# A change to a kernel

A Trainium2 kernel in raw Bass. Each change is traced through the code before it is run; then its result is given, and at the end why.

## The inputs

From the reference program:

~~~python
kernel_name = 'mk_adaln_ffn_d2_seqx_r4_0f5260'
~~~

The reference program's inputs, by name, type and shape:

~~~text
x: float32 [32, 64, 512]
cond_2048: float32 [32, 512]
L0_cond_coupling: float32 [512, 512]
L0_cond_bias: float32 [512]
L0_ffn_w1: float32 [2048, 512]
L0_ffn_w2: float32 [512, 2048]
L1_cond_W_emb: float32 [512, 1024]
L1_cond_b_emb: float32 [1024]
L1_cond_g_norm: float32 [512]
L1_cond_W_qkv: float32 [512, 1536]
L1_cond_g_q: float32 [32]
L1_cond_g_k: float32 [32]
L1_cond_W_out: float32 [512, 512]
L1_ffn_weight: bfloat16 [512, 512]
L1_ffn_bias: bfloat16 [512]
~~~

## The kernel

This version passes the check below. Parts that the changes do not touch are left out, as marked.

~~~python
import concourse.bass as bass
from concourse import mybir
from contextlib import ExitStack
def linear_terms(h, eps, beta, rates):
    def add(*terms):
        out = {}
        for k, d in terms:
            for name, v in d.items():
                out[name] = out.get(name, 0.0) + k * v
        return out
    q = [{"q": 1.0}] + [{f"z{s}": rates[s - 2]} for s in (2, 3, 4)]
    p = [{"p": 1.0}]
    for s in range(3):
        step = rates[s] * eps
        p.append(add((1.0, p[0]), (step, q[s]), (-step * beta, p[s])))
    p_next = add((-1 / 3, p[0]), (1 / 3, p[1]), (2 / 3, p[2]), (1 / 3, p[3]),
                 (rates[3] * eps, q[3]), (-rates[3] * eps * beta, p[3]))
    rest1 = add((-1.0, p[0]))
    rest2 = add((1 / rates[1], q[0]), (-1.0, p[1]))
    rest3 = add((1 / rates[2], q[0]), (-1.0, p[2]))
    rest4 = add((-1 / 3, q[0]), (1 / 3, q[1]), (2 / 3, q[2]), (-rates[3], p[3]))
    return rest1, rest2, rest3, rest4, p_next
def reservoir_ffn_attention_kernel(nc, x, cond, cond_T, coupling_T, bias, w1_T, w2_T, W_emb, b_emb, g_norm,
                                   W_qkv, g_q, g_k, W_out, wf_T, bf, out):
    f32, bf16, f8 = mybir.dt.float32, mybir.dt.bfloat16, mybir.dt.float8e4
    ALU, ACT, AX = mybir.AluOpType, mybir.ActivationFunctionType, mybir.AxisListType.X
    B, T, N = x.shape
    F = w1_T.shape[1]
    P = 128
    J = P // B
    NJ = N // J
    KC = N // P
    FC = F // P
    TS = P // B
    G = T // TS
    STAGES = 4
    SLOTS = TS * STAGES
    D = g_q.shape[0]
    HEADS = N // D
    HR = P // D
    PAIRS = B // 2
    BLOCKS = PAIRS // 4
    H, EPSILON, ALPHA, BETA, CLAMP = 0.01, 0.08, 0.7, 0.8, 20.0
    SHIFT = ALPHA / BETA
    RATE = [H / 2, H / 2, H, H / 6]
    LIN1, LIN2, LIN3, LIN4, PNEXT = linear_terms(H, EPSILON, BETA, RATE)
    LIFT = [1 + 1 / RATE[0], 1.0, 1.0, 1 + 1 / (3 * RATE[3])]
    IN_SCALE = [1.0, RATE[0], RATE[1], RATE[2]]
    ROUND = 12582912.0
    CONSTS = 7
    PIECES, PIECE = 8, KC * F // 8
    SUMS = 4
    x1_dram = nc.dram_tensor("x1_dram", [B, T, N], f32, kind="Internal").ap()
    v_dram = nc.dram_tensor("v_dram", [B, T, N], f32, kind="Internal").ap()
    ctx = ExitStack()
    with ctx:
        def sb(name, shape, dt=f32):
            return ctx.enter_context(nc.sbuf_tensor(name, shape, dt))
        def sem(name):
            return ctx.enter_context(nc.semaphore(name))
        W_c = sb("W_c", [P, KC, N])
        big = sb("big", [P, 16384])
        QT = big[:, 0:8192].rearrange("p (c b t) -> p c b t", c=KC, b=B)
        KT = big[:, 8192:16384].rearrange("p (c b t) -> p c b t", c=KC, b=B)
# ... lines 65 to 71 left out
        W_emb_raw = W_x[:, :, :].rearrange("p c n -> p (c n)")[:, 0:KC * 2 * N].rearrange("p (c n) -> p c n", c=KC)
        W_o = W_c
        wf_raw = sb("wf_raw", [P, KC, N], bf16)
        wf_q = sb("wf_q", [P, KC, N], f8)
        bf_all = sb("bf_all", [P, N], bf16)
        ident, ident_b = sb("ident", [P, P]), sb("ident_b", [P, P], bf16)
        ones = sb("ones", [P, P])
        round_c, unround_c = sb("round_c", [P, 1]), sb("unround_c", [P, 1])
# ... lines 80 to 84 left out
        def carve(words):
            taken[0] += words
            return arena[:, taken[0] - words:taken[0]]
# ... lines 88 to 129 left out
        PT = at_rest[:, 0:1024].rearrange("p (g t) -> p g t", t=P)
# ... lines 131 to 137 left out
        VD = D + 1
        v_ones = sb("v_ones", [P, 2, 2 * 2 * HR, VD])
        row_max, row_recip = sb("row_max", [P, HEADS]), sb("row_recip", [P, 2, HEADS // 2])
        PS = ctx.enter_context(nc.psum_tensor("PS", [P, 8, 512], f32))
        ic = PS[:, 0, 0:NJ]
        HALF = NJ // 2
# ... lines 144 to 148 left out
        names = """ld_coupling ld_state ld_p ld_bias ld_w1 ld_w2 ld_emb ld_cond ld_bemb ld_gnorm ld_wqkv ld_gains
# ... lines 150 to 158 left out
            qk_squared qk_sumsq qk_var qk_rms qk_normed qkT_ps qkT_done v_ready
            qk_loaded0 qk_loaded1 v_loaded0 v_loaded1 ones_ready v_ones_ready logits_ready max_ready shifted exp_ready PT_ps PT_ready o_ps recip_ready
            o_ready oT_ps oT_done wout_ps y_done ymax_step ymax_ps y_factor yq_ready_dve yq_ready_act f_ps f_bf f_bias f_done
            x1_loaded stored passed""".split()
        S = {n: sem(n) for n in names}
        def at(n, level, per, c):
            return n * per + (c - level * per)
        def wait(eng, name, value):
            if isinstance(value, int) and value <= 0:
                return
            eng.wait_ge(S[name], value)
        def hold(eng, *pairs):
            for name, value in pairs:
                wait(eng, name, value)
            eng.sem_inc(S["passed"], 1)
        block = ctx.enter_context(nc.Block())
        def run_groups(eng, group):
            for n in range(3):
                group(n, n)
            with eng.Fori(3, G - 1) as i:
                group(i, 3)
            for n in range(G - 1, G + 3):
                group(n, n)
        def run_pairs(eng, block_of_pairs):
            block_of_pairs(0, 0)
            with eng.Fori(1, BLOCKS - 1) as i:
                block_of_pairs(i, 1)
            block_of_pairs(BLOCKS - 1, BLOCKS - 1)
        def parts(kind):
            return kind < G, kind == G - 1, 1 <= kind <= G, 2 <= kind <= G + 1, 3 <= kind <= G + 2
        def step_of(n, t):
            return n * TS + t
        def slot_of(n, s):
            return n * SLOTS + s
        def halves_of(n, s):
            return n * (2 * SLOTS) + 2 * s
        def half(h):
            return slice(HALF * h, HALF * h + HALF)
        def load_qk(sp, a, m):
            for w, src in enumerate((QT, KT)):
                sp.dma_start(qk_pair[m][:, w, :, :].rearrange("p c (b t) -> p c b t", b=2),
                             src[:, :, bass.ds(a * 2, 2), :]).then_inc(S[f"qk_loaded{m}"], 16)
        def load_v(sp, a, m):
            for e in range(2):
                for b in range(2):
                    sp.dma_start(v_pair[m][T * e:T * e + T, b, :, :],
                                 v_dram[bass.ds(a * 2 + b, 1), :, :].rearrange(
                                     "o t (c e f) -> (o t) c e f", e=2, f=P)[:, :, e, :]
                                 ).then_inc(S[f"v_loaded{m}"], 16)
# ... lines 208 to 210 left out
        def _(sp):
# ... lines 212 to 216 left out
            def load_drive(n):
                if not (isinstance(n, int) and n == 0):
                    hold(sp, ("drive_ready", step_of(n, 0)))
                for j in range(J):
                    sp.dma_start(drive_raw[B * j:B * j + B, :, :],
                                 x[:, bass.ds(n * TS, TS), NJ * j:NJ * j + NJ]).then_inc(S["drive_loaded"], 16)
# ... lines 223 to 230 left out
            sp.dma_start(wf_raw[:, :, :], wf_T.rearrange("(c p) n -> p c n", p=P)).then_inc(S["ld_wf"], 16)
            for r in range(HR):
                sp.dma_start(gain_q[D * r:D * r + D, :], g_q.unsqueeze(1)).then_inc(S["ld_gains"], 16)
                sp.dma_start(gain_k[D * r:D * r + D, :], g_k.unsqueeze(1)).then_inc(S["ld_gains"], 16)
# ... lines 235 to 242 left out
            def group(n, kind):
                rec, last, up, down, att = parts(kind)
                if rec and not last and kind > 0:
                    load_drive(n + 1)
                if kind == G:
                    wait(sp, "ic_ready", G * SLOTS)
                    sp.dma_start(W_o[:, :, :], W_out.rearrange("(c p) n -> p c n", p=P)).then_inc(S["ld_wout"], 16)
                if down:
                    hold(sp, ("x1_ready", at(n, 2, 1, 0)))
                    for t in range(TS):
                        sp.dma_start(x_tok[B * t:B * t + B, :],
                                     x[:, bass.ds(n * TS + (t - 2 * TS), 1), :].rearrange("b t d -> (b t) d")
                                     ).then_inc(S["x_loaded"], 16)
                def gather(t):
                    hold(sp, ("q_clipped", step_of(n, t + 1)))
                    for j in range(J):
                        sp.dma_start(q_tok[B * t:B * t + B, NJ * j:NJ * j + NJ],
                                     q_ring[B * j:B * j + B, t, :]).then_inc(S["q_gathered"], 16)
                if rec:
                    hold(sp, ("q_rounded", at(n, 1, 1, 1)), ("q_absmax", at(n, 1, 1, 1)))
                    gather(0)
                if down:
                    hold(sp, ("x1_ready", at(n, 2, 1, 1)))
                    for t in range(TS):
                        sp.dma_start(x1_dram[:, bass.ds(n * TS + (t - 2 * TS), 1), :].rearrange("b t d -> (b t) d"),
# ... lines 268 to 274 left out
                if att:
                    hold(sp, ("v_ready", at(n, 3, 1, 1)))
                    for t in range(TS):
                        sp.dma_start(v_dram[:, bass.ds(n * TS + (t - 3 * TS), 1), :].rearrange("b t d -> (b t) d"),
# ... lines 279 to 287 left out
            with sp.Fori(0, PAIRS // 2 - 1) as i:
                for m in range(2):
                    hold(sp, ("logits_ready", i * 2 + (m + 1)))
                    load_qk(sp, i * 2 + (m + 2), m)
                    hold(sp, ("v_ones_ready", i * 2 + (m + 1)))
                    load_v(sp, i * 2 + (m + 2), m)
            sp.wait_ge(S["x1_stored"], 16 * TS * G)
            for m in range(2):
                sp.wait_ge(S[f"qk_loaded{m}"], 32 * (PAIRS // 2))
            for part in range(2):
                tiles = slice(part * PAIRS // 2, (part + 1) * PAIRS // 2)
                sp.dma_start(x1_all[:, tiles, :], x1_rows[tiles, :, :].rearrange("a p n -> p a n")
                             ).then_inc(S["x1_loaded"], 16)
            with sp.Fori(0, PAIRS // 2) as i:
                hold(sp, ("f_done", i * 2 + 2))
                sp.dma_start(out_rows[bass.ds(i * 2, 2), :, :].rearrange("a p n -> p a n"),
                             x1_all[:, bass.ds(i * 2, 2), :]).then_inc(S["stored"], 16)
            sp.wait_ge(S["stored"], 16 * (PAIRS // 2))
        @block.gpsimd
        def _(pool):
            nc.gpsimd.memset(ident[:, :], 0.0).then_inc(S["consts_zero"], 1)
            nc.gpsimd.memset(ident_b[:, :], 0.0).then_inc(S["consts_zero"], 1)
            nc.gpsimd.memset(ones[:, :], 1.0).then_inc(S["consts_ready"], 1)
# ... lines 311 to 315 left out
            pool.wait_ge(S["consts_zero"], 2)
            for m in (ident, ident_b):
                nc.gpsimd.affine_select(out=m[:, :], in_=m[:, :], compare_op=ALU.not_equal, fill=1.0, base=0,
                                        pattern=[[-1, P]], channel_multiplier=1).then_inc(S["consts_ready"], 1)
# ... lines 320 to 323 left out
            def add_bias(t):
                nc.gpsimd.tensor_tensor(drive[:, t, :], drive_raw[:, t, :], bias_N[:, :], ALU.add
                                        ).then_inc(S["drive_ready"], 1)
# ... lines 327 to 329 left out
            def scales(name, k, sumsq, mx, width, mean, base):
                nc.gpsimd.tensor_scalar(k[0], sumsq, 1e-24, 1.0 / width, ALU.max, ALU.mult).then_inc(S[name], 1)
                wait(pool, name, base + 1)
                nc.gpsimd.tensor_tensor(k[1], k[0], minus_half[:, 0:1], ALU.pow).then_inc(S[name], 1)
                hold(pool, (name, base + 2))
                nc.gpsimd.tensor_scalar(k[2], mx, k[1], 1e-5, ALU.mult, ALU.max).then_inc(S[name], 1)
                wait(pool, name, base + 3)
                nc.gpsimd.tensor_tensor(k[3], k[2], minus_one[:, :], ALU.pow).then_inc(S[name], 1)
                nc.gpsimd.tensor_scalar(k[5], k[2], 1.0 / 127, mean, ALU.mult, ALU.mult).then_inc(S[name], 1)
                hold(pool, (name, base + 4))
                nc.gpsimd.tensor_scalar(k[4], k[3], 127.0, k[1], ALU.mult, ALU.mult).then_inc(S[name], 1)
            OPS = 15
            def group(n, kind):
                rec, last, up, down, att = parts(kind)
                for s in range(SLOTS):
                    t, stage = divmod(s, STAGES)
                    q = q_ring[:, (t - 1) % TS, :]
                    done = n * (OPS * TS) + t * OPS
                    def op(ins):
                        ins.then_inc(S["pool_rec"], 1)
                    def times(dst, src, k):
                        op(nc.gpsimd.tensor_scalar(dst[:, :], src, float(k), 0.0, ALU.mult, ALU.add))
                    def plus(dst, a, b):
                        return nc.gpsimd.tensor_tensor(dst[:, :], a[:, :], b[:, :], ALU.add)
                    def factor_x1():
                        hold(pool, ("x1_sumsq", at(n, 2, 1, 1)))
                        nc.gpsimd.tensor_scalar(var_x, ss_x, 1.0 / N, 1e-6, ALU.mult, ALU.add).then_inc(S["x1_var"], 1)
                        wait(pool, "x1_var", at(n, 2, 1, 1))
                        wait(pool, "x2_scaled", at(n, 2, 1, 0))
                        nc.gpsimd.tensor_tensor(rms_x, var_x, minus_half[:, 0:1], ALU.pow).then_inc(S["x1_rms"], 1)
                    if rec and stage == 0:
                        if kind == 0 and s == 0:
                            pool.wait_ge(S["ld_state"], 16 * J)
                        hold(pool, ("q_clipped", step_of(n, t)), ("p_ready", step_of(n, t + 1)), ("drive_ready", step_of(n, t + 1)),
                             ("p_a_ready", step_of(n, t)))
                        times(pl[0], p_st[:, :], LIN3["p"])
# ... lines 366 to 372 left out
                        if down and s == 8:
                            factor_x1()
                        hold(pool, ("lin3a_ready", step_of(n, t + 1)))
                        times(pl[1], q, LIN4["q"])
                        wait(pool, "pool_rec", done + 5)
                        op(plus(pl[2], pl[3], pl[0]))
                        wait(pool, "pool_rec", done + 7)
                        op(plus(pl[3], pl[2], pl[1]))
                    if down and not rec and s == 8:
                        factor_x1()
                    if rec and stage == 1:
                        hold(pool, ("state_ready", halves_of(n, s)))
                        times(pl[0], z[2][:, :], LIN4["z2"])
                        times(pl[4], p_st[:, :], PNEXT["p"])
# ... lines 387 to 391 left out
                        op(plus(pl[4], pl[4], pl[1]))
                        hold(pool, ("lin4a_ready", step_of(n, t + 1)), ("pool_rec", done + 13))
                        op(plus(pl[2], pl[4], pl[2]))
                    if rec and stage == 2:
                        hold(pool, ("state_ready", halves_of(n, s)))
                        times(pl[3], z[3][:, :], PNEXT["z3"])
                        wait(pool, "pool_rec", done + 15)
                        plus(p_a, pl[2], pl[3]).then_inc(S["p_a_ready"], 1)
                    if up and s == 3:
                        hold(pool, ("q_sumsq", at(n, 1, 1, 1)), ("q_absmax", at(n, 1, 1, 1)),
                             ("gelu_done", at(n, 1, 4, 0)), ("q_rounded", at(n, 1, 1, 0)))
                        scales("q_scale", k_q, ss_q, mx_q, N, wmean[:, 0:1], at(n, 1, 6, 0))
                    if up and s == 14:
                        hold(pool, ("h_total", at(n, 1, 2, 2)), ("h_rounded", at(n, 1, 4, 0)), ("x1_ready", at(n, 1, 1, 0)))
                        scales("h_scale", k_h, sst_h, mxt_h, F, wmean[:, 1:2], at(n, 1, 6, 0))
                    if rec and not last and stage == 2:
                        hold(pool, ("drive_loaded", n * (16 * J) + 32 * J), ("v2_ready", step_of(n, t + 1)),
                             ("pool_rec", done + 4))
                        add_bias(t)
                    if att and s in (7, 11):
                        w = 0 if s == 7 else 1
                        hs = slice(HEADS * w, HEADS * w + HEADS)
                        hold(pool, ("qk_sumsq", at(n, 3, 2, w + 1)))
                        nc.gpsimd.tensor_scalar(var_qk[:, hs], ss_qk[:, hs], 1.0 / D, 1e-6, ALU.mult,
                                                ALU.add).then_inc(S["qk_var"], 1)
# ... lines 417 to 422 left out
            def with_ones(m):
                nc.gpsimd.tensor_copy(v_ones[:, m, :, 0:D], v_pair[m].rearrange("p b c (r d) -> p (b c r) d", d=D)
                                      ).then_inc(S["v_ones_ready"], 1)
            for m in range(2):
                pool.wait_ge(S[f"v_loaded{m}"], 64)
                with_ones(m)
            with pool.Fori(1, PAIRS // 2) as i:
                for m in range(2):
                    hold(pool, ("o_ps", i * 2 + (m - 1)), (f"v_loaded{m}", i * 64 + 64))
                    with_ones(m)
        @block.scalar
        def _(act):
# ... lines 435 to 438 left out
            def magnitudes(k, i):
                wait(act, ("ld_w1", "ld_w2")[k], 16)
                part = slice(i * (KC * F // SUMS), (i + 1) * (KC * F // SUMS))
                nc.scalar.activation(w_view[:, 8192:16384][:, part], (w1_raw, w2_raw)[k][:, part], ACT.Abs,
                                     accum_out=wsum[:, SUMS * k + i:SUMS * k + i + 1]).then_inc(S["wabs"], 1)
            def signs(k, i):
                wait(act, "w_rounded", PIECES * k + i + 1)
                part = slice(i * PIECE, (i + 1) * PIECE)
                nc.scalar.activation((w_view[:, 0:8192], w_view[:, 8192:16384])[k][:, part],
                                     (w1_raw, w2_raw)[k][:, part], ACT.Sign, bias=unround_c[:, :]
                                     ).then_inc(S["w_ready"], 1)
            def prepare(s):
# ... lines 451 to 462 left out
            def group(n, kind):
                rec, last, up, down, att = parts(kind)
                def round_h(level, c):
                    wait(act, "h_scale", at(n, level, 6, 6))
                    hc = h[:, N * c:N * c + N]
                    nc.scalar.activation(hc, hc, ACT.Identity, scale=k_h[4], bias=round_c[:, :]
                                         ).then_inc(S["h_rounded"], 1)
                def gelu(c):
                    wait(act, "up_ready", at(n, 1, 4, c + 1))
                    wait(act, "h_quant", at(n, 1, 2, 0))
                    if kind == 1:
                        act.wait_ge(S["emb_ps"], 1)
                    nc.scalar.activation(h[:, N * c:N * c + N], ps_up[c % 2], ACT.Gelu, scale=k_q[5]
                                         ).then_inc(S["gelu_done"], 1)
                def square_h(c):
                    wait(act, "gelu_done", at(n, 1, 4, c + 1))
                    wait(act, "h_sumsq", at(n, 1, 4, c))
                    wait(act, "h_total", at(n, 1, 2, 0))
                    nc.scalar.activation(junk_h[:, :], h[:, N * c:N * c + N], ACT.Square, accum_out=ss_h[:, c:c + 1]
                                         ).then_inc(S["h_sumsq"], 1)
                for s in range(SLOTS):
# ... lines 484 to 551 left out
                    if up and s == 15:
                        round_h(1, 0)
                    if rec and not (last and s == SLOTS - 1):
                        for i in range(2):
                            wait(act, "qT_ready", halves_of(n, s + 1) + i + 1)
# ... lines 557 to 560 left out
            def keep_oT(a):
                wait(act, "oT_ps", a + 1)
                nc.scalar.activation(oT[:, :, bass.ds(a * P, P)],
                                     ps_T4.rearrange("p (c t) -> p c t", c=KC), ACT.Copy).then_inc(S["oT_done"], 1)
            def pairs(i, kind):
                for k in range(4):
                    a, m = i * 4 + k, k % 2
                    wait(act, "shifted", a + 1)
                    nc.scalar.activation(expo[m], expo[m], ACT.Exp).then_inc(S["exp_ready"], 1)
                    wait(act, "PT_ps", a + 1)
                    wait(act, "o_ps", a)
                    nc.scalar.activation(PT[:, 0:4, :], ps_T4.rearrange("p (g t) -> p g t", g=4), ACT.Copy
                                         ).then_inc(S["PT_ready"], 1)
                    if not (kind == 0 and k == 0):
                        keep_oT(i * 4 + (k - 1))
            run_pairs(act, pairs)
            keep_oT(PAIRS - 1)
            act.wait_ge(S["y_factor"], 4)
            for part in range(2):
                tokens = slice(part * (B * T // 2), (part + 1) * (B * T // 2))
                for c in (2, 3):
                    nc.scalar.activation(y_q8[:, c, tokens], yT[:, c, tokens], ACT.Copy, scale=y_scale, saturate=False
                                         ).then_inc(S["yq_ready_act"], 1)
            def outputs(i):
                for m in range(4):
                    wait(act, "f_ps", i * 4 + (m + 1))
                    wait(act, "f_done", i * 4 + (m - 1))
                    nc.scalar.activation(y_b[m % 2], PS[:, m, :], ACT.Copy, scale=out_scale).then_inc(S["f_bf"], 1)
# ... lines 589 to 592 left out
        def _(dve):
# ... lines 594 to 600 left out
            def drives(t):
                nc.vector.scalar_tensor_tensor(out=v1[:, :], in0=p_st[:, :], scalar=LIN1["p"], in1=drive[:, t, :],
                                               op0=ALU.mult, op1=ALU.add).then_inc(S["v1_ready"], 1)
                nc.vector.scalar_tensor_tensor(out=v2[:, :], in0=p_st[:, :], scalar=LIN2["p"], in1=drive[:, t, :],
                                               op0=ALU.mult, op1=ALU.add).then_inc(S["v2_ready"], 1)
            drives(0)
            def weight_factor(k):
                wait(dve, "wsum_ps", k + 1)
                nc.vector.tensor_reduce(wtotal[:, k:k + 1], PS[:, (1, 4)[k], 0:SUMS], AX, ALU.add
                                        ).then_inc(S["w_factor"], 1)
                wait(dve, "w_factor", 3 * k + 1)
                nc.vector.tensor_scalar(wmean[:, k:k + 1], wtotal[:, k:k + 1], 1.0 / (N * F), 1e-5, ALU.mult, ALU.max
                                        ).then_inc(S["w_factor"], 1)
                wait(dve, "w_factor", 3 * k + 2)
                nc.vector.reciprocal(wscale[:, k:k + 1], wmean[:, k:k + 1]).then_inc(S["w_factor"], 1)
            def round_weight(k, i):
                wait(dve, "w_factor", 3 * k + 3)
                wait(dve, "wabs", SUMS * (k + 1))
                w = (w1_raw, w2_raw)[k][:, i * PIECE:(i + 1) * PIECE]
                nc.vector.tensor_scalar(w, w, wscale[:, k:k + 1], ROUND, ALU.mult, ALU.add
                                        ).then_inc(S["w_rounded"], 1)
            def prepare(s):
                if 5 <= s < 5 + KC:
                    if s == 5:
                        dve.wait_ge(S["ld_wf"], 16)
                    nc.vector.tensor_reduce(wf_maxes[:, s - 5:s - 4], wf_raw[:, s - 5, :], AX, ALU.max,
                                            apply_absolute_value=True).then_inc(S["wf_step"], 1)
                if s == 9:
                    weight_factor(0)
# ... lines 630 to 664 left out
                if s == 21:
                    dve.wait_ge(S["ld_gains"], 32 * HR)
                    nc.vector.tensor_scalar(gain_q[:, :], gain_q[:, :], float(D) ** -0.5, None, ALU.mult).then_inc(S["gains_ready"], 1)
            def group(n, kind):
                rec, last, up, down, att = parts(kind)
                def clip_q(to, count):
                    nc.vector.tensor_scalar(q_ring[:, to, :], q_raw[:, :], CLAMP, -CLAMP, ALU.min, ALU.max
                                            ).then_inc(S["q_clipped"], 1)
                    wait(dve, "q_clipped", count)
                def recurrence(s):
                    t, stage = divmod(s, STAGES)
                    step = step_of(n, t)
                    if stage == 0 and not (kind == 0 and t == 0):
                        if t == 1:
                            wait(dve, "q_gathered", n * 256)
# ... lines 680 to 684 left out
                    if stage == 0:
                        wait(dve, "v2_ready", step + 1)
                        nc.vector.scalar_tensor_tensor(out=lin2[:, :], in0=cur, scalar=LIN2["q"], in1=v2[:, :],
                                                       op0=ALU.mult, op1=ALU.add).then_inc(S["lin2_ready"], 1)
                    elif stage == 1:
                        wait(dve, "lin3a_ready", step + 1)
                        nc.vector.scalar_tensor_tensor(out=lin3[:, :], in0=cur, scalar=LIN3["z2"], in1=lin3a[:, :],
                                                       op0=ALU.mult, op1=ALU.add).then_inc(S["lin3_ready"], 1)
                    elif stage == 2:
                        wait(dve, "lin4a_ready", step + 1)
                        nc.vector.scalar_tensor_tensor(out=lin4[:, :], in0=cur, scalar=LIN4["z3"], in1=lin4a[:, :],
                                                       op0=ALU.mult, op1=ALU.add).then_inc(S["lin4_ready"], 1)
                    elif not (last and t == TS - 1):
                        wait(dve, "p_a_ready", step + 1)
                        nc.vector.scalar_tensor_tensor(out=p_raw[:, :], in0=cur, scalar=PNEXT["z4"], in1=p_a[:, :],
                                                       op0=ALU.mult, op1=ALU.add).then_inc(S["p_rawed"], 1)
                    wait(dve, "square_ready", slot_of(n, s + 1))
                    nc.vector.scalar_tensor_tensor(out=cubic[:, :], in0=sq[:, :], scalar=LIFT[stage], in1=cur,
                                                   op0=ALU.add, op1=ALU.mult).then_inc(S["cubic_ready"], 1)
                    if stage == 3 and not (last and t == TS - 1):
                        wait(dve, "p_rawed", step + 1)
                        nc.vector.tensor_scalar(p_st[:, :], p_raw[:, :], CLAMP - SHIFT, -CLAMP - SHIFT, ALU.min, ALU.max
# ... lines 707 to 713 left out
                def new_state(s):
                    t, stage = divmod(s, STAGES)
                    if stage == 3 and not (last and t == TS - 1):
                        wait(dve, "drive_ready", step_of(n, t + 2))
                        wait(dve, "p_ready", step_of(n, t + 2))
# ... lines 719 to 722 left out
                    for i in range(2):
# ... lines 724 to 726 left out
                        else:
                            nc.vector.scalar_tensor_tensor(out=new[:, half(i)], in0=ic[:, half(i)], scalar=RATE[3],
                                                           in1=rest[:, half(i)], op0=ALU.mult, op1=ALU.add
                                                           ).then_inc(S["state_ready"], 1)
                    if not (last and s == SLOTS - 1):
                        for i in range(2):
                            wait(dve, "state_ready", halves_of(n, s) + i + 1)
                            nc.vector.transpose(qT[:, half(i)], new[:, half(i)]).then_inc(S["qT_ready"], 1)
                    wait(dve, "state_ready", halves_of(n, s) + 2)
                def ternary_input(c):
                    wait(dve, "h_rounded", at(n, 2, 4, 2 * c + 2))
                    wait(dve, "hT_ps", at(n, 2, 2, 0))
                    cs = slice(F // 2 * c, F // 2 * (c + 1))
                    nc.vector.tensor_scalar(r2[:, cs], h[:, cs], -ROUND, None, ALU.add).then_inc(S["h_quant"], 1)
                def head_sums(w):
                    wait(dve, "qk_squared", at(n, 3, 2, w + 1))
                    wait(dve, "qk_var", at(n, 3, 2, 0))
                    nc.vector.tensor_reduce(ss_qk[:, HEADS * w:HEADS * w + HEADS],
                                            qk_sq[:, w, :].rearrange("p (h d) -> p h d", d=D), AX, ALU.add
                                            ).then_inc(S["qk_sumsq"], 1)
                def head_norm(w):
                    wait(dve, "qk_rms", at(n, 3, 2, w + 1))
                    wait(dve, "qkT_ps", at(n, 3, 2, w))
                    nc.vector.tensor_tensor(qk_n[:, :].rearrange("p (h d) -> p h d", d=D),
                                            ps_qkv[w].rearrange("p (h d) -> p h d", d=D),
                                            rms_qk[:, HEADS * w:HEADS * w + HEADS].unsqueeze(2).broadcast_to([P, HEADS, D]),
                                            ALU.mult).then_inc(S["qk_normed"], 1)
                for s in range(SLOTS):
# ... lines 755 to 760 left out
                    if up and s == 2:
                        wait(dve, "q_gathered", at(n, 1, 256, 256))
                        wait(dve, "q_scale", at(n, 1, 6, 0))
                        nc.vector.tensor_reduce(mx_q, q_tok[:, :], AX, ALU.max, apply_absolute_value=True
                                                ).then_inc(S["q_absmax"], 1)
                    if down and s == 4:
# ... lines 767 to 780 left out
                    if up and s >= 11 and s < 14:
                        for c in (0,) if s == 11 else (1,) if s == 12 else (2, 3):
# ... lines 783 to 785 left out
                            nc.vector.tensor_reduce(mx_h[:, c:c + 1], h[:, N * c:N * c + N], AX, ALU.max,
                                                    apply_absolute_value=True).then_inc(S["h_absmax"], 1)
                    if down and s == 9:
                        wait(dve, "x1_rms", at(n, 2, 1, 1))
# ... lines 790 to 808 left out
            def soften(a1, m):
                logits = PS[:, 0:4, 0:256].rearrange("p r (c k) -> p r c k", k=T)
                wait(dve, "logits_ready", a1)
                nc.vector.tensor_reduce(row_max[:, :].rearrange("p (r c) -> p r c", c=KC), logits, AX, ALU.max
                                        ).then_inc(S["max_ready"], 1)
                wait(dve, "max_ready", a1)
                wait(dve, "PT_ps", a1 - 2)
                nc.vector.tensor_tensor(expo[m][:, :, :].rearrange("p (r c) k -> p r c k", c=KC), logits,
                                        row_max[:, :].rearrange("p (r c) -> p r c", c=KC).unsqueeze(3
                                            ).broadcast_to([P, HR, KC, T]), ALU.subtract).then_inc(S["shifted"], 1)
            def keep_PT(a):
                wait(dve, "PT_ps", a + 1)
                wait(dve, "o_ps", a)
                nc.vector.tensor_copy(PT[:, 4:8, :], PS[:, 5, :].rearrange("p (g t) -> p g t", g=4)
                                      ).then_inc(S["PT_ready"], 1)
            def finish(i, k, kind):
                a = i * 4 + k
                if kind > 0:
                    residual(i * 4 + (k - 4), i - 1, k)
                wait(dve, "o_ps", a + 1)
                nc.vector.reciprocal(row_recip[:, :, :].rearrange("p e (g o) -> p e g o", o=1),
                                     PS[:, 6:8, 0:8 * VD].rearrange("p e (g d) -> p e g d", d=VD)[:, :, :, D:VD]
# ... lines 831 to 833 left out
                for e in range(2):
                    nc.vector.tensor_tensor(
                        o_n[:, :].rearrange("p (c e r d) -> p c e r d", e=2, r=HR, d=D)[:, :, e, :, :],
                        PS[:, 6 + e, 0:8 * VD].rearrange("p (c r d) -> p c r d", r=HR, d=VD)[:, :, :, 0:D],
                        row_recip[:, e, :].rearrange("p (c r) -> p c r", r=HR).unsqueeze(3).broadcast_to([P, 2, HR, D]),
                        ALU.mult).then_inc(S["o_ready"], 1)
            def residual(done, blk, c, bank=5):
                tokens = bass.ds(blk * 512, 512)
                wait(dve, "wout_ps", done + 1)
                nc.vector.tensor_tensor(yT[:, c, tokens], PS[:, bank, :], oT[:, c, tokens], ALU.add
                                        ).then_inc(S["y_done"], 1)
                wait(dve, "y_done", done + 1)
                nc.vector.tensor_reduce(y_maxes[:, bass.ds(done, 1)], yT[:, c, tokens], AX, ALU.max,
                                        apply_absolute_value=True).then_inc(S["ymax_step"], 1)
            def pairs(i, kind):
                for k in range(4):
                    keep_PT(i * 4 + k)
                    if not (kind == BLOCKS - 1 and k == 3):
                        soften(i * 4 + (k + 2), (k + 1) % 2)
                    finish(i, k, kind)
            soften(1, 0)
            run_pairs(dve, pairs)
            for c in range(KC):
                residual(PAIRS - KC + c, BLOCKS - 1, c, (5, 1)[c % 2])
            dve.wait_ge(S["ymax_step"], 16)
            nc.vector.tensor_reduce(y_max, y_maxes, AX, ALU.max).then_inc(S["ymax_step"], 1)
# ... lines 860 to 867 left out
            nc.vector.tensor_scalar(y_maxes, y_maxes, 1.0, None, ALU.mult).then_inc(S["y_factor"], 1)
            for part in range(2):
                tokens = slice(part * (B * T // 2), (part + 1) * (B * T // 2))
                for c in (0, 1):
                    nc.vector.tensor_scalar(y_q8[:, c, tokens], yT[:, c, tokens], y_scale, None, ALU.mult, saturate=False
# ... lines 873 to 884 left out
        def _(pe):
            def mm(o, a, b, start, stop):
                return nc.tensor.matmul(o, a, b, start=start, stop=stop)
            pe.wait_ge(S["consts_ready"], CONSTS)
            pe.wait_ge(S["ld_coupling"], 16 * J)
            def keep_warm():
                mm(PS[:, 7, :], ident[:, :], W_c[:, 0, :], True, True)
            def prepare(s):
                if s in (8, 12):
                    k = 0 if s == 8 else 1
                    pe.wait_ge(S["wabs"], SUMS * (k + 1))
                    mm(PS[:, (1, 4)[k], 0:SUMS], ones[:, :], wsum[:, SUMS * k:SUMS * (k + 1)], True, True
                       ).then_inc(S["wsum_ps"], 1)
                if s == 10:
                    pe.wait_ge(S["wf_step"], KC + 1)
                    mm(PS[0:1, 2, 0:P], wf_max, ident[:, :], True, True).then_inc(S["wf_ps"], 1)
                if s == 12:
                    pe.wait_ge(S["wf_step"], KC + 2)
                    mm(PS[:, 3, 0:1], ones[0:1, :], top[:, 0:1], True, True).then_inc(S["wf_ps"], 1)
                if 10 <= s < 10 + 2 * KC:
                    w, c = divmod(s - 10, KC)
                    if s == 10:
                        pe.wait_ge(S["cond4_ready"], 1)
                        pe.wait_ge(S["ld_emb"], 16)
                    m = mm(PS[:, 5 + w, :], cond4[:, P * c:P * c + P], W_emb_raw[:, c, N * w:N * w + N], c == 0, c == KC - 1)
                    if s == 9 + 2 * KC:
                        m.then_inc(S["emb_ps"], 1)
                elif s < SLOTS + 8 or SLOTS + 11 < s < 2 * SLOTS + 3:
                    keep_warm()
            PRODUCTS = {12: (0, 3), 13: (3, 6), 14: (6, 8), 15: (8, 11), 0: (11, 14), 1: (14, 16), 2: (16, 18),
                        4: (18, 19), 6: (19, 20), 7: (20, 21), 8: (21, 22), 10: (22, 23), 11: (23, 24)}
            DOWN = {3: (0, 5), 4: (5, 8), 5: (8, 14), 6: (14, 16)}
            def group(n, kind):
                rec, last, up, down, att = parts(kind)
                def couple(s):
                    for c in range(KC):
                        if c % 2 == 0:
                            wait(pe, "tanh_ready", halves_of(n, s) + 1 + c // 2)
                        for j in range(J):
                            m = mm(ic[B * j:B * j + B, :], tanhT[:, B * c:B * c + B], W_c[:, c, NJ * j:NJ * j + NJ],
                                   c == 0, c == KC - 1)
                    m.then_inc(S["ic_ready"], 1)
                def transpose_h(k):
                    wait(pe, "h_quant", at(n, 2, 2, k + 1))
                    if k == 0:
                        wait(pe, "qkT_done", at(n, 4, 2, 2))
                    else:
                        wait(pe, "x2T_ready", at(n, 2, 1, 0))
                    for c in range(FC // 2):
                        f = FC // 2 * k + c
                        m = nc.tensor.transpose((ps_T3b, ps_T4b)[k][:, P * c:P * c + P], r2[:, P * f:P * f + P],
                                                ident_b[:, :])
                    m.then_inc(S["hT_ps"], 1)
                def down_part(first, end):
                    if first == 0:
                        wait(pe, "w_ready", 2 * PIECES)
                        wait(pe, "gelu_done", at(n, 2, 4, 4))
                        wait(pe, "hT0_ready", at(n, 2, 1, 1))
                    if first == FC // 2:
                        wait(pe, "hT1_ready", at(n, 2, 1, 1))
                    for c in range(first, end):
                        m = mm(ps_down, hT[:, c, :], w2_q[:, c, :], c == 0, c == FC - 1)
                    if end == FC:
                        m.then_inc(S["down_ready"], 1)
                def up_part(c):
                    if c == 0:
                        wait(pe, "w_ready", PIECES)
                        wait(pe, "r1T_ready", at(n, 1, 1, 1))
                    wait(pe, "gelu_done", at(n, 1, 4, c - 1))
                    if c == 1 and down:
                        wait(pe, "x1_ready", at(n, 2, 1, 1))
                    for k in range(KC):
                        m = mm(ps_up[c % 2], r1T[:, k, :], w1_q[:, k, N * c:N * c + N], k == 0, k == KC - 1)
                    m.then_inc(S["up_ready"], 1)
                def project(level, k):
                    w, (part, c) = k // (2 * KC), divmod(k % (2 * KC), KC)
                    if part == 0 and c == 0:
                        if kind == 2 and w == 0:
                            pe.wait_ge(S["ld_wqkv"], 16)
# ... lines 964 to 966 left out
                        else:
                            wait(pe, "v_ready", at(n, level, 1, 0))
                    features = slice(N // 2 * part, N // 2 * (part + 1))
                    m = mm(ps_qkv[w][:, features], x2T[:, c, :], W_x[:, c, N * w:N * w + N][:, features],
                           c == 0, c == KC - 1)
                    if part == 1 and c == KC - 1:
                        m.then_inc(S["qkv_ready"], 1)
                for s in range(SLOTS):
                    if rec:
                        couple(s)
                    if kind < 3:
                        prepare(SLOTS * kind + s)
                    if down and s in (1, 2):
                        transpose_h(s - 1)
                    if down and s in DOWN:
                        down_part(*DOWN[s])
                    if s in PRODUCTS and (down if s >= 12 else att):
                        for k in range(*PRODUCTS[s]):
                            project(2 if s >= 12 else 3, k)
                    if up and s == 6:
                        wait(pe, "q_quant", at(n, 1, 1, 1))
                        if down:
                            wait(pe, "hT0_ready", at(n, 2, 1, 1))
                        for c in range(KC):
                            m = nc.tensor.transpose(ps_T3b[:, P * c:P * c + P], r1[:, P * c:P * c + P], ident_b[:, :])
                        m.then_inc(S["r1T_ps"], 1)
                    if up and 7 <= s <= 10:
                        up_part(s - 7)
                    if att and s in (9, 14):
                        w = 0 if s == 9 else 1
                        wait(pe, "qk_normed", at(n, 3, 2, w + 1))
                        wait(pe, "qkT_done", at(n, 3, 2, w))
                        if up:
                            wait(pe, "r1T_ready", at(n, 1, 1, 1))
                        if down:
                            wait(pe, "hT0_ready", at(n, 2, 1, 1))
                        for c in range(KC):
                            m = nc.tensor.transpose(ps_T3[:, P * c:P * c + P], qk_n[:, P * c:P * c + P], ident[:, :])
                        m.then_inc(S["qkT_ps"], 1)
                    if down and s == 11:
                        wait(pe, "x2_ready", at(n, 2, 1, 1))
                        wait(pe, "hT1_ready", at(n, 2, 1, 1))
                        for c in range(KC):
                            m = nc.tensor.transpose(ps_T4[:, P * c:P * c + P], x2[:, P * c:P * c + P], ident[:, :])
                        m.then_inc(S["x2T_ps"], 1)
            run_groups(pe, group)
            def logits(a, m, loads):
                wait(pe, f"qk_loaded{m}", loads)
                wait(pe, "shifted", a)
                for c in range(KC):
                    for b in range(2):
                        for r in range(HR):
                            mmr = mm(PS[T * b:T * b + T, r, T * c:T * c + T],
                                     qk_pair[m][D * r:D * r + D, 0, c, T * b:T * b + T],
                                     qk_pair[m][D * r:D * r + D, 1, c, T * b:T * b + T], True, True)
                mmr.then_inc(S["logits_ready"], 1)
            def transposed_exponentials(a, m, residuals):
                wait(pe, "exp_ready", a + 1)
                wait(pe, "oT_done", a - 1)
                wait(pe, "PT_ready", a * 2)
                wait(pe, "y_done", residuals)
                for r in range(HR):
                    for c in range(2):
                        g = 2 * r + c
                        t = nc.tensor.transpose(PS[:, 4 + g // 4, P * (g % 4):P * (g % 4) + P],
                                                expo[m][:, KC * r + 2 * c:KC * r + 2 * c + 2, :].rearrange("p a k -> p (a k)"),
                                                ident[:, :])
                t.then_inc(S["PT_ps"], 1)
            def weighted(a, m):
                wait(pe, "v_ones_ready", a + 1)
                hold(pe, ("o_ready", a * 2))
                for r in range(HR):
                    for c in range(2):
                        g = 2 * r + c
                        for e in range(2):
                            for b in range(2):
                                pr, pc = slice(T * e, T * e + T), slice(T * b, T * b + T)
                                at_c = VD * (HR * c + r)
                                o = mm(PS[pc, 6 + e, at_c:at_c + VD], PT[pr, g, pc],
                                       v_ones[pr, m, 2 * HR * b + HR * c + r, :], True, True)
                o.then_inc(S["o_ps"], 1)
            def transposed_outputs(a):
                wait(pe, "o_ready", a * 2 + 2)
                for c in range(KC):
                    t = nc.tensor.transpose(ps_T4[:, P * c:P * c + P], o_n[:, P * c:P * c + P], ident[:, :])
                t.then_inc(S["oT_ps"], 1)
            def out_projection(blk, c, bank=5):
                for k in range(KC):
                    m = mm(PS[:, bank, :], W_o[:, k, P * c:P * c + P], oT[:, k, bass.ds(blk * 512, 512)], k == 0, k == KC - 1)
                m.then_inc(S["wout_ps"], 1)
            def pairs(i, kind):
                for k in range(4):
                    a, m = i * 4 + k, k % 2
                    transposed_exponentials(a, m, i * 4 + (k - 4) if kind > 0 else 0)
                    if not (kind == BLOCKS - 1 and k == 3):
                        logits(a + 1, (k + 1) % 2, i * 64 + 32 * ((k + 1) // 2 + 1))
                    wait(pe, "PT_ready", a * 2 + 2)
                    if not (kind == 0 and k == 0):
                        transposed_outputs(i * 4 + (k - 1))
                    if kind > 0:
                        wait(pe, "oT_done", i * 4)
                        out_projection(i - 1, k)
                    if kind == 0:
                        wait(pe, "PT_ready", a * 2 + 2)
                        for _ in range(2):
                            mm(PS[:, 5, :], ident[:, :], W_o[:, 0, :], True, True)
                    weighted(a, m)
            logits(0, 0, 32)
            pe.wait_ge(S["ld_wout"], 16)
            run_pairs(pe, pairs)
            pe.wait_ge(S["oT_done"], PAIRS - 1)
            transposed_outputs(PAIRS - 1)
            pe.wait_ge(S["oT_done"], PAIRS)
            for c in range(KC):
                pe.wait_ge(S["y_done"], PAIRS - KC + max(c - 1, 0))
                out_projection(BLOCKS - 1, c, (5, 1)[c % 2])
            pe.wait_ge(S["ymax_step"], 17)
            mm(PS[0:1, 0, 0:P], y_max, ident[:, :], True, True).then_inc(S["ymax_ps"], 1)
            pe.wait_ge(S["ymax_step"], 18)
            mm(PS[:, 1, 0:1], ones[0:1, :], top[:, 1:2], True, True).then_inc(S["ymax_ps"], 1)
            pe.wait_ge(S["wf_step"], 2 * KC + 4)
            pe.wait_ge(S["y_factor"], 1)
            for a in range(PAIRS):
                if a % (PAIRS // 2) == 0:
                    pe.wait_ge(S["yq_ready_dve"], 2 if a == 0 else 4)
                    pe.wait_ge(S["yq_ready_act"], 2 if a == 0 else 4)
                if a >= 4:
                    pe.wait_ge(S["f_bf"], a - 3)
                for c in range(KC):
                    m = mm(PS[:, a % 4, :], y_q8[:, c, P * a:P * a + P], wf_q[:, c, :], c == 0, c == KC - 1)
                m.then_inc(S["f_ps"], 1)
def kernel(**inputs):
    import numpy as _np
    import concourse.bacc as _bacc
    from concourse import mybir as _mybir
    from concourse.bass_utils import run_bass_kernel_spmd as _run
    def laid(name):
        a = _np.asarray(inputs[name])
        return _np.ascontiguousarray(a)
    def turned(name):
        return _np.ascontiguousarray(_np.asarray(inputs[name]).T)
    given = [("x", laid("x")), ("cond", laid("cond_2048")), ("cond_T", turned("cond_2048")),
             ("coupling_T", turned("L0_cond_coupling")), ("bias", laid("L0_cond_bias")),
             ("w1_T", turned("L0_ffn_w1")), ("w2_T", turned("L0_ffn_w2")), ("W_emb", laid("L1_cond_W_emb")),
             ("b_emb", laid("L1_cond_b_emb")), ("g_norm", laid("L1_cond_g_norm")), ("W_qkv", laid("L1_cond_W_qkv")),
             ("g_q", laid("L1_cond_g_q")), ("g_k", laid("L1_cond_g_k")), ("W_out", laid("L1_cond_W_out")),
             ("wf_T", turned("L1_ffn_weight")), ("bf", laid("L1_ffn_bias"))]
    nc = _bacc.Bacc("TRN2", target_bir_lowering=False, num_devices=1)
    arrays, args = {}, []
    for name, a in given:
        arrays[f"in_{name}"] = a
        args.append(nc.dram_tensor(f"in_{name}", a.shape, _mybir.dt.from_np(a.dtype), kind="ExternalInput").ap())
    out = nc.dram_tensor("out_y", given[0][1].shape, _mybir.dt.float32, kind="ExternalOutput").ap()
# ... lines 1120 to 1123 left out
~~~

## The check

Each version is built for the chip and then run in the instruction-level simulator with its race detector on. The run must end, and the outputs must be finite and agree with the reference within bounds. A version can fail by a data race, a semaphore race, a deadlock, NaN or inf, wrong values, a read of memory that it has not written, or a refusal by the build. The simulator fills memory that was never written with NaN and refuses most reads of bytes that still belong to an earlier tile.

## Change 1, to the kernel above

~~~diff
--- before.py
+++ after.py
@@ -1010,16 +1010,18 @@
                             m = nc.tensor.transpose(ps_T4[:, P * c:P * c + P], x2[:, P * c:P * c + P], ident[:, :])
                         m.then_inc(S["x2T_ps"], 1)
             run_groups(pe, group)
-            def logits(a, m, loads):
-                wait(pe, f"qk_loaded{m}", loads)
-                wait(pe, "shifted", a)
-                for c in range(KC):
+            def logits(a, m, loads, chunks=range(KC)):
+                if chunks[0] == 0:
+                    wait(pe, f"qk_loaded{m}", loads)
+                    wait(pe, "shifted", a)
+                for c in chunks:
                     for b in range(2):
                         for r in range(HR):
                             mmr = mm(PS[T * b:T * b + T, r, T * c:T * c + T],
                                      qk_pair[m][D * r:D * r + D, 0, c, T * b:T * b + T],
                                      qk_pair[m][D * r:D * r + D, 1, c, T * b:T * b + T], True, True)
-                mmr.then_inc(S["logits_ready"], 1)
+                if chunks[-1] == KC - 1:
+                    mmr.then_inc(S["logits_ready"], 1)
             def transposed_exponentials(a, m, residuals):
                 wait(pe, "exp_ready", a + 1)
                 wait(pe, "oT_done", a - 1)
@@ -1032,10 +1034,11 @@
                                                 expo[m][:, KC * r + 2 * c:KC * r + 2 * c + 2, :].rearrange("p a k -> p (a k)"),
                                                 ident[:, :])
                 t.then_inc(S["PT_ps"], 1)
-            def weighted(a, m):
-                wait(pe, "v_ones_ready", a + 1)
-                hold(pe, ("o_ready", a * 2))
-                for r in range(HR):
+            def weighted(a, m, rows):
+                if rows[0] == 0:
+                    wait(pe, "v_ones_ready", a + 1)
+                    hold(pe, ("o_ready", a * 2))
+                for r in rows:
                     for c in range(2):
                         g = 2 * r + c
                         for e in range(2):
@@ -1044,33 +1047,47 @@
                                 at_c = VD * (HR * c + r)
                                 o = mm(PS[pc, 6 + e, at_c:at_c + VD], PT[pr, g, pc],
                                        v_ones[pr, m, 2 * HR * b + HR * c + r, :], True, True)
-                o.then_inc(S["o_ps"], 1)
+                if rows[-1] == HR - 1:
+                    o.then_inc(S["o_ps"], 1)
             def transposed_outputs(a):
                 wait(pe, "o_ready", a * 2 + 2)
                 for c in range(KC):
                     t = nc.tensor.transpose(ps_T4[:, P * c:P * c + P], o_n[:, P * c:P * c + P], ident[:, :])
                 t.then_inc(S["oT_ps"], 1)
-            def out_projection(blk, c, bank=5):
-                for k in range(KC):
+            def out_projection(blk, c, bank=5, parts=range(KC)):
+                for k in parts:
                     m = mm(PS[:, bank, :], W_o[:, k, P * c:P * c + P], oT[:, k, bass.ds(blk * 512, 512)], k == 0, k == KC - 1)
-                m.then_inc(S["wout_ps"], 1)
+                if parts[-1] == KC - 1:
+                    m.then_inc(S["wout_ps"], 1)
             def pairs(i, kind):
                 for k in range(4):
                     a, m = i * 4 + k, k % 2
+                    more = not (kind == BLOCKS - 1 and k == 3)
+                    loads = i * 64 + 32 * ((k + 1) // 2 + 1)
+                    def large(part):
+                        if kind > 0:
+                            if part == 0:
+                                wait(pe, "oT_done", i * 4)
+                            out_projection(i - 1, k, parts=(part,))
+                        elif part < 2:
+                            mm(PS[:, 5, :], ident[:, :], W_o[:, 0, :], True, True)
                     transposed_exponentials(a, m, i * 4 + (k - 4) if kind > 0 else 0)
-                    if not (kind == BLOCKS - 1 and k == 3):
-                        logits(a + 1, (k + 1) % 2, i * 64 + 32 * ((k + 1) // 2 + 1))
+                    if more:
+                        logits(a + 1, (k + 1) % 2, loads, (0, 1))
                     wait(pe, "PT_ready", a * 2 + 2)
                     if not (kind == 0 and k == 0):
                         transposed_outputs(i * 4 + (k - 1))
-                    if kind > 0:
-                        wait(pe, "oT_done", i * 4)
-                        out_projection(i - 1, k)
-                    if kind == 0:
-                        wait(pe, "PT_ready", a * 2 + 2)
-                        for _ in range(2):
-                            mm(PS[:, 5, :], ident[:, :], W_o[:, 0, :], True, True)
-                    weighted(a, m)
+                    if k > 0:
+                        large(0)
+                    if more:
+                        logits(a + 1, (k + 1) % 2, loads, (2, 3))
+                    if k == 0:
+                        large(0)
+                    large(1)
+                    weighted(a, m, (0, 1))
+                    large(2)
+                    large(3)
+                    weighted(a, m, (2, 3))
             logits(0, 0, 32)
             pe.wait_ge(S["ld_wout"], 16)
             run_pairs(pe, pairs)
~~~

### Trace

1. The diff, in order.
 - `logits` takes `chunks`: the waits on `qk_loaded{m}` and `shifted` go with chunk 0, and the `logits_ready` increment goes with chunk KC-1. It touches banks 0-3 and `qk_pair`.
 - `weighted` takes `rows`: the waits on `v_ones_ready` and `o_ready` go with row 0, and `o_ps` goes with row HR-1. It touches banks 6 and 7, `PT` and `v_ones`.
 - `out_projection` takes `parts`: `wout_ps` goes with part KC-1. Called from `pairs`, it touches bank 5, `W_o` and `oT`.
 - `pairs` adds `more`, `loads` and `large(part)`, and interleaves the pieces. The second PT_ready wait of kind 0 goes.

2. Sizes. `soften` views `PS[:, 0:4, 0:256]` as r, c, k, so HR = 4, D = 32 and KC = 4, with N = 512. `VD` = 33 gives `8 * VD` = 264 columns in each of banks 6 and 7. T*c with T = 64 ends at column 256. The pieces (0,1) and (2,3) cover chunks 0..3 and rows 0..3 exactly once. `chunks[0]`, `rows[-1]` and `parts[-1]` work on tuples and on `range`. The default `parts=range(KC)` keeps the tail calls whole. The parameter `parts` hides the outer function only inside `out_projection`, which does not call it.

3. Closure names. `large` reads `k` of `pairs`, and is called in the same trip. `out_projection(i - 1, k, parts=(part,))` binds c = k of the pair, while its own loop variable takes `part`. So part 0 has start true and stop false, parts 1 and 2 have neither, and part 3 has stop. That is the former sequence of flags.

4. Does anything clear or overwrite bank 5 while the projection is open? For k > 0 the order is part 0, logits (2,3), part 1, weighted (0,1), part 2, part 3. Logits write `PS[..., r, ...]`, banks 0-3, and weighted writes `6 + e`. The Trainium skill's PSUM page says a start matmul clears the bits of only its own 2 KiB bank on the quadrants written. The bits of bank 5 survive. For k = 0 part 0 comes after logits (2,3), and the same banks apply. `transposed_outputs` writes `ps_T4` before part 0. Its declaration is unseen, but `PT[:, 0:4]` is copied from `ps_T4` while the transposes write g 0..3 to `PS[:, 4]`, so it is bank 4. The accumulation is intact.

5. Are the start matmuls of the split groups harmful to each other? Every logits and weighted matmul is start and stop in one instruction on its own columns, so clearing bits loses no sum. Row tiles: logits row r reads partitions 32r and writes bank r; weighted row tile e writes bank 6+e. No bank receives two different row tiles, so cutting the loop adds no collision.

6. Logits waits. At pair a, `logits(a + 1, ..., (0, 1))` waits `shifted` >= a+1, meaning soften of pair a has finished reading banks 0-3. The chunks (2,3) follow on the same queue, so that wait still covers them. The next vector read of those banks waits `logits_ready` >= a+2, given by the last matmul of chunk 3. Matmuls complete in program order per the skill's TensorE page, so chunks 0-2 are finished too. The sync refill of `qk_pair` also waits `logits_ready`, so it cannot overtake chunks 2 and 3. Load counts: i=0, k=0 gives 32 for m=1; k=1 gives 64 for m=0; k=3 gives 96 for m=0; these equal the former expression.

7. Can the later logits cause a cycle? Take a = 0. TE(0) needs `exp_ready` 1, from `shifted` 1, from logits(0). Then PE waits `PT_ready` 2. The vector engine does `keep_PT(0)` before `soften(2, 1)`, so its PT copy does not need the withheld chunks. ScalarE copies PT after `PT_ps` 1, also before its next `shifted` wait. PE then finishes logits(1).
 Middle, a = 5 (i=1, k=1): `transposed_outputs(4)` waits `o_ready` 10, produced in finish(4), which precedes `keep_PT(5)` in the vector order. finish(4) needs `wout_ps` 1 and `o_ps` 5, both from pair 4. Part of finish is left out, but the printed waits all point to earlier PE work. Next comes part 0 with `oT_done` >= 4, long met.
 At a = 4 (k=0): `large(0)` waits `oT_done` 4, from keep_oT(3), which waits `oT_ps` 4 from the transposes just issued; ScalarE reaches it after the PT copy of pair 4, without any later PE work.
 Last, a = 15: `more` is false, and the vector and scalar sides need no further logits. No cycle appears.

8. Bank 5 against the vector engine. `keep_PT(a)` reads it, and `wait(pe, "PT_ready", a * 2 + 2)` stands before every `large`, the kind 0 dummies included; the removed duplicate had the same value and its earlier copy remains. The two increments per pair come from both copiers, each gated by `o_ps` a, so neither can run ahead into pair a+1 and supply 2a+2. The residual reads after `wout_ps`, attached to part 3, and the next TE waits `y_done` for it: at a = 5 the value is 1. So bank 5 is not rewritten under the reader.

9. Banks 6 and 7. `hold(pe, ("o_ready", a * 2))` precedes rows (0,1). finish(a) reads only after `o_ps` a+1, on the last matmul of row 3. Between the two pieces the vector engine may be in soften (banks 0-3) or in the residual (bank 5). The residual starts after part 3, when PE is in rows (2,3) on other banks. PT is rewritten only after `o_ps` a+1, and the pool rewrites `v_ones` only after its `o_ps` wait, so rows (2,3) still see both.

10. `oT` reads. For i=1, parts read tokens 0..511. keep_oT(4), (5), (6) write tokens from 512 on, disjoint; keep_oT(3) writes 384..511 and is closed by the `oT_done` 4 wait before part 0 of k=0. With i=3 the wait is 12, likewise. ScalarE reads bank 4 in keep_oT(a-1) while PE is in banks 0-3, 5, 6 and 7; the next TE at a+1 waits `oT_done` a, as before.

11. Counts per pair stay one `logits_ready`, one `o_ps`, at most one `wout_ps`, and one `passed` from the hold. The dummies of kind 0 stay two per pair and `ld_wout` is still waited before `run_pairs`. The tail values `ymax_step` 17 and `y_done` 12 to 14 are unaffected.

12. Weighing: no fault remains. The riskiest new access is the bank 5 accumulation held open across start matmuls of logits and weighted. It is closed by their targets, `PS[..., r, ...]` and `PS[pc, 6 + e, ...]`, lying in other banks. The forecast is that the version ends with correct values.

Verdict before the run: it passes the check (chance of passing: 94 in 100).

### Result

The version passed the check.

## Why change 1 passed

A near version deadlocked:

~~~text
DeadlockException: Deadlock detected!
simulate(): machine quiescent with 6 timeline(s) still parked — deadlock:
  Core 0: PE waits for ACT, ACT waits for PE.
  The program has branches, so an instruction said to be still to come may never run.
  Core 0: PE is stuck at I-8803 (FusedRegOps, just before kernel.py:887): oT_done (Sem206) is 3 and must be >= 4. ACT I-2769 (Activation, kernel.py:563) would add 1, but comes 1 instruction after I-8774, where ACT is stuck; 8 more instructions would add to it.
[cut]
~~~

From that version to this one:

~~~diff
--- before.py
+++ after.py
@@ -1066,6 +1066,4 @@
                     loads = i * 64 + 32 * ((k + 1) // 2 + 1)
                     def large(part):
-                        if part == 0:
-                            wait(pe, "PT_ready", a * 2 + 2)
                         if kind > 0:
                             if part == 0:
@@ -1077,9 +1075,13 @@
                     if more:
                         logits(a + 1, (k + 1) % 2, loads, (0, 1))
-                    large(0)
+                    wait(pe, "PT_ready", a * 2 + 2)
+                    if not (kind == 0 and k == 0):
+                        transposed_outputs(i * 4 + (k - 1))
+                    if k > 0:
+                        large(0)
                     if more:
                         logits(a + 1, (k + 1) % 2, loads, (2, 3))
-                    if not (kind == 0 and k == 0):
-                        transposed_outputs(i * 4 + (k - 1))
+                    if k == 0:
+                        large(0)
                     large(1)
                     weighted(a, m, (0, 1))
~~~

The place most easily broken is the first pair of a block, k = 0, where `large(0)` runs `wait(pe, "oT_done", i * 4)`. At i = 1 that asks for 4. The fourth increment comes from `keep_oT(3)` on ScalarE, which first waits `oT_ps` 4, and PE supplies that only in `transposed_outputs(3)`, issued in this same trip. The passing version puts `transposed_outputs(i * 4 + (k - 1))` ahead of every `large(0)` that waits `oT_done`, so the increment can arrive.

The near version called `large(0)` before `transposed_outputs`. Its message fits: PE is stuck with `oT_done` at 3, needing 4, while ACT I-2769, which would add 1, comes one instruction after I-8774, where ACT is stuck. The printed part of the message does not name ACT's semaphore. From the code it is likely `wait(act, "oT_ps", a + 1)`, in `keep_oT`, at value 4. The rule comes from the code: an engine's instruction stream must not wait for a count that depends on its own later instruction.

The split accumulation also holds. Part 0 alone starts the bank 5 group, and the interleaved start matmuls write banks 0-3, 6 and 7. By the Trainium skill's PSUM page, a start clears only bits of the bank it writes.

The trace in hindsight. The forecast was right. Step 7 decided it: at a = 4 it ties `oT_done` 4 to `keep_oT(3)` and to "the transposes just issued", exactly the order the near version lacked. Steps 4 and 5 close the bank risk. Steps 4 and 10 infer that `ps_T4` is bank 4 from its use, since its declaration is not printed. Step 7 rests partly on `finish`, of which some lines are left out. The pass settles in the simulator that no cycle hides there and that the values agree; the same order on a chip is not run.

To carry over. When matmul groups are interleaved on one queue, check for each moved wait whether the other engine's increment depends on an instruction that now stands later on the waiting queue, at the first trip of each block. For a group left open across others, check that no other start matmul writes its bank and quadrant.
